# A change to a kernel

A Trainium2 kernel in raw Bass. Each change is traced through the code before it is run; then its result is given, and at the end why.

## The inputs

From the reference program:

~~~python
kernel_name = 'mk_conv_seq_d2_conv_nhwc384_r4_8acd6d'
~~~

The reference program's inputs, by name, type and shape:

~~~text
x: float32 [16, 16, 16, 96]
L0_conv_n1_g: float32 [96]
L0_conv_n1_b: float32 [96]
L0_conv_w_in: float32 [96, 192]
L0_conv_b_in: float32 [192]
L0_conv_k_conv: float32 [3, 3, 1, 192]
L0_conv_on_g: float32 [192]
L0_conv_on_b: float32 [192]
L0_conv_w_out: float32 [192, 96]
L0_conv_b_out: float32 [96]
L0_conv_n2_g: float32 [96]
L0_conv_n2_b: float32 [96]
L0_conv_w1: float32 [96, 384]
L0_conv_b1: float32 [384]
L0_conv_w2: float32 [384, 96]
L0_conv_b2: float32 [96]
L1_conv_norm1_scale: float32 [96]
L1_conv_norm1_bias: float32 [96]
L1_conv_Wu: float32 [96, 96]
L1_conv_bu: float32 [96]
L1_conv_Wg: float32 [96, 96]
L1_conv_bg: float32 [96]
L1_conv_A: float32 [96, 96]
L1_conv_norm2_scale: float32 [96]
L1_conv_norm2_bias: float32 [96]
L1_conv_mlp_w1: float32 [96, 384]
L1_conv_mlp_b1: float32 [384]
L1_conv_mlp_w2: float32 [384, 96]
L1_conv_mlp_b2: float32 [96]
~~~

## The kernel

This version passes the check below. Parts that the changes do not touch are left out, as marked.

~~~python
from contextlib import ExitStack
import concourse.bass as bass
from concourse import mybir
F32 = mybir.dt.float32
F32R = mybir.dt.float32r
ALU = mybir.AluOpType
ACT = mybir.ActivationFunctionType
IMAGES, SIDE, D = 16, 16, 96
INNER, HIDDEN, STEPS = 2 * D, 4 * D, 8
DECAY, GAIN = 0.6, 0.4
P = 128
TOKENS = SIDE * SIDE
TILES = IMAGES // 2
TILE = 2 * TOKENS
CHUNKS = TILE // P
# ... lines 16 to 42 left out
def tile_known(t):
    return not isinstance(t, int) or 0 <= t < TILES
# ... lines 45 to 48 left out
def wait(engine, sem, count):
    if not isinstance(count, int) or count > 0:
        engine.wait_ge(sem, count)
def build(nc, x, cols_d, rows_d, w0_d, w1_d, mix_d, ident_d, out):
    x_d = x.rearrange("(t i p) f -> t p i f", i=2, p=P)
    out_d = out.rearrange("(t i p) f -> t p i f", i=2, p=P)
    with ExitStack() as ctx:
        def sb(name, cols, dt=F32, rows=P):
            return ctx.enter_context(nc.sbuf_tensor(name, [rows, cols], dt))
# ... lines 58 to 60 left out
        pM = ctx.enter_context(nc.psum_tensor("pM", [P, 2 * BANK], F32))
        bank = {b: ctx.enter_context(nc.psum_tensor(f"bank{b}", [P, 512], F32)) for b in (0, 1, 4, 5)}
        bank[2], bank[3] = pA[:, 0:BANK], pA[:, BANK:2 * BANK]
        bank[6], bank[7] = pM[:, 0:BANK], pM[:, BANK:2 * BANK]
        pB = bank[1]
        cols = sb("cols", len(COLS))
        rows = sb("rows", 3 * D)
        w0 = sb("w0", 1248)
        w1 = sb("w1", 960)
        mix = sb("mix", 2 * TOKENS)
        ident = sb("ident", P)
        ones = sb("ones", P)
        onbA, onbB = sb("onbA", P), sb("onbB", P)
        p_first, diag = sb("p_first", AT_B + IMG + ROW + 2), sb("diag", 9 * P)
        w1_f, m1_f, ug_f = sb("w1_f", 384), sb("m1_f", 384), sb("ug_f", 2 * D)
        lhs_w, lhs_bA, lhs_bB = sb("lhs_w", D + 1), sb("lhs_bA", D + 1), sb("lhs_bB", D + 1)
        wi_f = sb("wi_f", 384)
        wi_h, w1_h, m1_h, ug_h = (sb(n, c, F32R) for n, c in (
            ("wi_h", 384), ("w1_h", 384), ("m1_h", 384), ("ug_h", 2 * D)))
        wi_l, w1_l, m1_l, ug_l = (sb(n, c, F32R) for n, c in (
            ("wi_l", 384), ("w1_l", 384), ("m1_l", 384), ("ug_l", 2 * D)))
        woA_f, woB_f = sb("woA_f", D), sb("woB_f", D)
        woA, woBB = sb("woA", D), sb("woBB", 2 * D)
        woB0, woB1 = woBB[:, 0:D], woBB[:, D:2 * D]
        a_half, lhs_ug, lhs_m1 = sb("a_half", D), sb("lhs_ug", D), sb("lhs_m1", D)
        bias = sb("bias", 16)
        brow, brow_p, wo_mean = sb("brow", D), sb("brow_p", D), sb("wo_mean", D)
        B = {n: bias[:, k:k + 1] for k, n in enumerate(
            ["b1_0", "b1_1", "b1_2", "m1_0", "m1_1", "m1_2", "u", "g", "u_neg_half", "g_half"])}
        def col(name, n=P):
            k = COLS.index(name)
            return cols[0:n, k:k + 1]
        x_all = sb("x_all", TILES * CHUNKS * D)
        st1, var1, rs1 = sb("st1", 12), sb("var1", 4), sb("rs1", 4)
        st2, var2, rs2, ng2 = sb("st2", 12), sb("var2", 4), sb("rs2", 4), sb("ng2", 4)
        stm, varm, rsm = sb("stm", 12), sb("varm", 4), sb("rsm", 4)
        st3, var3, rs3 = sb("st3", 12), sb("var3", 4), sb("rs3", 4)
        st4, var4, rs4 = sb("st4", 12), sb("var4", 4), sb("rs4", 4)
        power, minus = (sb(n, 4) for n in ("power", "minus"))
        xn1, xn2, xn3, xn4 = (sb(f"xn{k}", CHUNKS * D) for k in (1, 2, 3, 4))
        xc1, xc2 = (sb(f"xc{k}", TILE) for k in (1, 2))
        xh1, xh2, xh3, xh4 = (sb(f"xh{k}", TILE, F32R) for k in (1, 2, 3, 4))
        xl1, xl2, xl3, xl4 = (sb(f"xl{k}", TILE, F32R) for k in (1, 2, 3, 4))
        cA = [sb(f"cA{k}", (2 * SIDE + 1) * SIDE) for k in range(2)]
        cB = [sb(f"cB{k}", TOKENS) for k in range(2)]
        local = sb("local", 2 * 2 * INNER)
# ... lines 107 to 112 stand in the diff
        h8 = sb("h8", TILE)
        x4, x4b, y = sb("x4", CHUNKS * D), sb("x4b", CHUNKS * D), sb("y", CHUNKS * D)
        hid1 = sb("hid1", HJ * TILE)
        s = {n: sem(n) for n in (
            "cols_loaded", "ident_loaded", "w_in_loaded", "rows_loaded", "w0_loaded", "w0_rest_loaded", "mix_loaded",
            "w1_loaded", "ones_set", "pads_zero", "x_rows_set", "p_zero", "lhs_ready", "lhs_psum", "wi_ready",
            "onb_ready", "wo_psum", "wo_copied", "wo_ready", "brow_ready", "w1_high", "w1_low",
            "x_ones", "trx_first", "p_first_psum", "tap0_first", "conv_first",
            "lhs1_ready", "diag_act", "diag_dve", "diag_pool", "first_b_psum", "first_b_ready", "l1_psum", "l1_copied", "prep_high", "prep_low",
            "x_even_loaded", "x_odd_loaded", "bn1_step", "var1_ready", "ln1_step", "xn1_ready", "trx_done", "x1_split", "x1_lo",
# ... lines 123 to 129 stand in the diff
            "hid1_psum", "gelu1_done", "m2_done", "y_ready", "y_stored")}
        block = ctx.enter_context(nc.Block())
        def x_tile(t):
            return x_all[:, bass.ts(t, CHUNKS * D)]
        def x_landed(t):
            return s[("x_even_loaded", "x_odd_loaded")[t % 2]], 16 * (t // 2) + 16
        def half(h):
            return slice(h * TOKENS, (h + 1) * TOKENS)
        def rec(k, h):
            return bank[REC_BANK[2 * h + k % 2]][0:D, 0:TOKENS]
        def run(engine, body0, body1, turn, head=lambda i: None):
            for i in range(-2, 3):
                body0(i)
            for i in range(3, TILES - 2):
                body0(i)
            for i in range(TILES - 2, TILES + 1):
                body0(i)
                head(i)
            turn()
            body1(1)
            body1(2)
            for i in range(3, TILES - 2):
                body1(i)
            for i in range(TILES - 2, TILES + 2):
                body1(i)
        def mix_first(g):
            return g in (0, TILES - 2)
        def ln2_bank(t):
            return bank[1 if t >= TILES - 2 else 0]
        def w_out_bank(t):
            return bank[1 if t >= TILES - 1 else 0]
        def m1_bank(t, j):
            return bank[(M1_LAST if is_last(t) else M1_BANK)[j]]
        def last_bank(h):
            return bank[(T_BANK, 5)[h]]
        def x4_count(t):
            return t + 2 if is_last(t) else t + 1
        def chunks(h):
            return slice(2 * h * D, 2 * (h + 1) * D)
        def gu_bank(t):
            return (2, 3) if peeled(t, 0) else M1_BANK[1:]
# ... lines 171 to 198 left out
        def _(sp):
            def load_x(t):
                if t >= 2:
                    sp.wait_ge(*x_landed(t - 2))
                sp.dma_start(x_tile(t).rearrange("p (i f) -> p i f", i=2), x_d[t]).then_inc(x_landed(t)[0], 16)
# ... lines 204 to 224 left out
        def _(pool):
# ... lines 226 to 232 left out
            ones_row = ones[D:D + 1, :].unsqueeze(1).broadcast_to([1, CHUNKS, P])
# ... lines 234 to 244 left out
            def normalize(xn, v, ng, rs, ready):
                for k in range(CHUNKS):
                    pool.tensor_scalar(xn[:, k * D:(k + 1) * D], v[:, k * D:(k + 1) * D], ng[:, k:k + 1],
                                       rs[:, k:k + 1], ALU.add, ALU.mult).then_inc(ready, 1)
            def add_row(res, v, row, ready):
                pool.tensor_tensor(res.rearrange("p (k c) -> p k c", c=D),
                                   v.rearrange("p (k c) -> p k c", c=D),
                                   row.unsqueeze(1).broadcast_to([P, CHUNKS, D]), ALU.add).then_inc(ready, 1)
            def setup_diag():
                pool.wait_ge(s["cols_loaded"], 16)
                pool.wait_ge(s["ident_loaded"], 16)
                for k in range(2 * DIAGS, 9):
                    pool.tensor_scalar(diag[:, k * P:(k + 1) * P], ident[:, :], col(f"kB{k}"), None, ALU.mult)\
                        .then_inc(s["diag_pool"], 1)
            def setup_wi_low():
                pool.wait_ge(s["wi_ready"], 2)
                pool.wait_ge(s["diag_pool"], 9 - 2 * DIAGS)
                pool.tensor_tensor(wi_l[0:D + 1, :], wi_f[0:D + 1, :], wi_h[0:D + 1, :].bitcast(F32), ALU.subtract)\
                    .then_inc(s["wi_ready"], 1)
                pool.wait_ge(s["wi_ready"], 3)
            def setup_lhs1():
                pool.wait_ge(s["cols_loaded"], 16)
                pool.wait_ge(s["ident_loaded"], 16)
                for lhs, name in ((lhs_ug, "s3"), (lhs_m1, "s4")):
                    pool.tensor_scalar(lhs[0:D, :], ident[0:D, 0:D], -1.0 / D, col(name, D), ALU.add, ALU.mult)\
                        .then_inc(s["lhs1_ready"], 1)
            def setup_w1_low():
                pool.wait_ge(s["w1_high"], 2)
                pool.tensor_tensor(w1_l[0:D, :], w1_f[0:D, :], w1_h[0:D, :].bitcast(F32), ALU.subtract)\
                    .then_inc(s["w1_low"], 1)
            def setup_w_out():
                pool.wait_ge(s["wo_copied"], WO_COPIES)
                pool.wait_ge(s["rows_loaded"], 16)
                pool.tensor_tensor(brow[:, :], brow_p[:, :], rows[:, 0:D], ALU.add).then_inc(s["brow_ready"], 1)
                pool.wait_ge(s["onb_ready"], 4)
                for k, (res, v, lo, hi) in enumerate(((woA, woA_f, 0, P), (woB0, woB_f, 0, HB),
                                                      (woB1, woB_f, HB, P))):
                    wait(pool, s["wo_ready"], k)
                    pool.tensor_tensor(res[lo:hi, :], v[lo:hi, :], wo_mean[lo:hi, :], ALU.add)\
                        .then_inc(s["wo_ready"], 1)
                pool.wait_ge(s["wo_ready"], 3)
            def setup2():
                for count, low, v, high in ((3, ug_l, ug_f, ug_h), (4, m1_l, m1_f, m1_h)):
                    pool.wait_ge(s["prep_high"], count)
# ... lines 289 to 295 stand in the diff
                    inverse_std(rs1, var1, s["ln1_step"])
                if peeled(i, 1):
                    ln1_std()
                if tile_known(f) and not peeled(f, 0):
                    pool.wait_ge(s["x1_split"], 2 * f + 2)
                    wait(pool, s["p_psum"], 2 * f)
                    split_low(xl1, xc1, xh1).then_inc(s["x1_lo"], 1)
                if peeled(i, 0):
                    setup_lhs1()
                if tile_known(g):
                    pool.wait_ge(s["x2_split"], 2 * g + 2)
                    wait(pool, s["hid_psum"], 3 * g)
                    split_low(xl2, xc2, xh2).then_inc(s["x2_lo"], 1)
                if tile_known(g):
                    add_row(x_tile(g), x2[:, :], rows[:, D:2 * D], s["x2b_ready"])
                if tile_known(n) and not peeled(i, 1):
                    ln1_std()
                if peeled(i, -1):
                    setup_diag()
                    setup_wi_low()
                if tile_known(m):
                    pool.wait_ge(s["varm_ready"], m + 1)
                    inverse_std(rsm, varm, s["lnm_step"])
                    if peeled(i, 1):
# ... lines 320 to 325 stand in the diff
                    wait(pool, s["tr2_done"], m)
                    pool.wait_ge(s["ln2_step"], 2 * m + 2)
                if tile_known(m):
                    normalize(xn2, x2, ng2, rs2, s["xn2_ready"])
                if tile_known(c):
                    pool.wait_ge(*x_landed(c))
                    if peeled(i, 0):
                        setup_w_out()
                        pool.wait_ge(s["brow_ready"], 1)
                    wait(pool, s["x2_ready"], 4 * c)
                    add_row(xb[:, :], x_tile(c), brow[:, :], s["xb_ready"])
            def ln3_std(n):
                if tile_known(n):
                    pool.wait_ge(s["var3_ready"], n + 1)
                    wait(pool, s["xn3_ready"], 4 * n)
                    inverse_std(rs3, var3, s["ln3_step"])
            def add_q(c, k):
                if tile_known(c):
                    pool.wait_ge(s["q_ready"], QS * c + 2 * k + 1)
                    wait(pool, s["hs_step"], 2 * c + k // 2)
                    pool.tensor_tensor(hs[c % 2][0:D, :], hs[c % 2][0:D, :], moved(c, k)[0:D, :], ALU.add)\
                        .then_inc(s["hs_step"], 1)
            def head(i):
                if i == TILES - 2:
                    ln3_std(0)
                if i == TILES - 1:
                    ln3_std(1)
            def turn():
                add_q(0, 1)
                add_q(0, 3)
                body0(TILES + 1)
                ln3_std(2)
            def body1(i):
                n, c, m = i + 2, i, i - 1
                if tile_known(m):
                    pool.wait_ge(s["var4_ready"], m + 1)
                    wait(pool, s["xn4_ready"], 4 * m)
                    inverse_std(rs4, var4, s["ln4_step"])
                add_q(c, 1)
                add_q(c, 3)
# ... lines 366 to 372 left out
        def _(act):
            act.dma_start(cols[:, :], cols_d).then_inc(s["cols_loaded"], 16)
            act.dma_start(ident[:, :], ident_d).then_inc(s["ident_loaded"], 16)
            def split_high(xc, xh, src, done):
                act.activation(xc, src, ACT.Copy).then_inc(done, 1)
                act.activation(xh, src, ACT.Copy).then_inc(done, 1)
            def w0s(name, n=P):
                return w0[0:n, W0[name][0]:W0[name][1]]
            def setup_diag():
                act.wait_ge(s["cols_loaded"], 16)
                act.wait_ge(s["ident_loaded"], 16)
                for k in range(DIAGS):
                    act.activation(diag[:, k * P:(k + 1) * P], ident[:, :], ACT.Copy, scale=col(f"kB{k}"))\
                       .then_inc(s["diag_act"], 1)
            def setup_wi_high():
                act.wait_ge(s["wi_ready"], 1)
                act.activation(wi_h[0:D + 1, :], wi_f[0:D + 1, :], ACT.Copy).then_inc(s["wi_ready"], 1)
            def setup_on():
                act.wait_ge(s["cols_loaded"], 16)
                act.wait_ge(s["ones_set"], 1)
                for res, name in ((onbA, "on_bA"), (onbB, "on_bB")):
                    act.activation(res[:, :], ones[:, :], ACT.Copy, scale=col(name)).then_inc(s["onb_ready"], 1)
                act.wait_ge(s["w0_loaded"], 16)
                for res, w, name in ((woA_f, "w_outA", "on_gA"), (woB_f, "w_outB", "on_gB")):
                    act.activation(res[:, :], w0s(w), ACT.Copy, scale=col(name)).then_inc(s["onb_ready"], 1)
            def setup_w1():
                act.wait_ge(s["w0_rest_loaded"], 16)
                act.activation(w1_f[0:D, :], w0s("w1", D), ACT.Copy, scale=col("n2_g", D)).then_inc(s["w1_high"], 1)
                act.wait_ge(s["w1_high"], 1)
                act.activation(w1_h[0:D, :], w1_f[0:D, :], ACT.Copy).then_inc(s["w1_high"], 1)
            def setup_w_out():
                act.wait_ge(s["wo_psum"], 1)
                act.activation(brow_p[:, :], bank[0][:, P:P + D], ACT.Copy).then_inc(s["wo_copied"], 1)
                act.activation(wo_mean[:, :], bank[0][:, P + D:P + 2 * D], ACT.Copy, scale=-1.0 / INNER)\
# ... lines 407 to 410 left out
            def setup1():
                act.wait_ge(s["w1_loaded"], 16)
                act.activation(a_half[0:D, :], w1[0:D, W1["A"][0]:W1["A"][1]], ACT.Copy, scale=0.5)\
# ... lines 414 to 421 left out
                act.activation(ug_f[0:D, :], bank[6][0:D, 0:2 * D], ACT.Copy).then_inc(s["l1_copied"], 1)
            def setup_m1():
                act.wait_ge(s["l1_psum"], 2)
                act.activation(m1_f[0:D, :], bank[7][0:D, 0:384], ACT.Copy).then_inc(s["l1_copied"], 1)
            def setup2():
                act.wait_ge(s["l1_copied"], L1_COPIES)
                for name, source, scale in (("u_neg_half", "u", -0.5), ("g_half", "g", 0.5)):
                    act.activation(B[name][0:D], B[source][0:D], ACT.Copy, scale=scale)\
                       .then_inc(s["prep_high"], 1)
                act.activation(ug_h[0:D, :], ug_f[0:D, :], ACT.Copy).then_inc(s["prep_high"], 1)
                act.activation(m1_h[0:D, :], m1_f[0:D, :], ACT.Copy).then_inc(s["prep_high"], 1)
            def gelu0(g, banks, parts=range(HJ)):
                if 0 in parts:
                    wait(act, s["w2_done"], g)
                for j in parts:
                    act.wait_ge(s["hid_psum"], 3 * g + j + 1)
                    act.activation(hid[:, j * TILE:(j + 1) * TILE], bank[banks[j]][:, :], ACT.Gelu,
                                   bias=B[f"b1_{j}"]).then_inc(s["gelu_done"], 1)
            def split3(f):
                if tile_known(f):
# ... lines 442 to 444 left out
                    act.activation(xh3[0:D, :], bank[T_BANK][0:D, :], ACT.Copy).then_inc(s["x3_split"], 1)
            def normalize1(n):
# ... lines 447 to 451 left out
                xt = x_tile(n)
                for k in range(2 if peeled(n, 0) else CHUNKS):
                    act.activation(xn1[:, k * D:(k + 1) * D], xt[:, k * D:(k + 1) * D], ACT.Copy,
                                   scale=rs1[:, k:k + 1]).then_inc(s["xn1_ready"], 1)
            def first_taps(f, groups=(0, 1)):
                if not tile_known(f):
                    return
                for grp in groups:
                    acc, src = tap_views(f, 0)[grp]
                    if peeled(f, 0) and grp == 0:
                        for h, psum, done in ((0, "p_first_psum", "tap0_first"), (1, "p_psum", "tap0_done")):
                            acc, src = first_views((0, 8)[h], h)
                            act.wait_ge(s[psum], 1)
                            act.activation(acc, src, ACT.Copy, scale=col(("kA0", "kA8")[h])).then_inc(s[done], 1)
                        continue
                    act.wait_ge(s["p_psum"], 2 * f + 1 + grp)
                    if peeled(f, 0) and grp == 1:
                        act.activation(p_first[:, :], pB[:, 0:p_first.shape[1]], ACT.Copy)\
# ... lines 470 to 472 left out
                    act.activation(acc, src, ACT.Copy, scale=col(("kA0", "kB0")[grp]))\
                       .then_inc(s["tap0_done"], 1)
            def body0(i):
                n, f, m, g = i + 2, i + 1, i - 1, i - 2
                if tile_known(m):
                    for k in range(2):
                        if k == 0:
                            act.wait_ge(s["cT_done"], 2 * m + 2)
                            wait(act, s["mix_done"], 2 * m)
                        act.activation(local[:, k * 384:(k + 1) * 384], bank[4 + k][:, 0:384],
                                       ACT.Copy).then_inc(s["local_ready"], 1)
                if peeled(i, TILES):
                    split3(0)
                def split1():
                    if peeled(f, 0):
                        for h, moved_in in ((0, "trx_first"), (1, "trx_done")):
                            act.wait_ge(s[moved_in], 1)
                            act.activation(xc1[0:D, half(h)].rearrange("c (p a) -> c a p", a=2), first_image(h),
                                           ACT.Copy).then_inc(s["x1_split"], 1)
                        return
                    act.wait_ge(s["trx_done"], f + 1)
                    wait(act, s["x1_lo"], f - 1)
                    wait(act, s["p_psum"], 2 * f)
                    split_high(scan_order(xc1), scan_order(xh1), scan_psum(), s["x1_split"])
                if peeled(i, 1):
                    normalize1(2)
                    setup_w_out()
                elif tile_known(f):
                    split1()
                if peeled(i, 2):
                    setup1()
                    setup_m1()
                def split2():
                    act.wait_ge(s["tr2_done"], g + 1)
                    wait(act, s["x2_lo"], g)
                    wait(act, s["hid_psum"], 3 * g)
                    split_high(xc2[0:D, :], xh2[0:D, :], ln2_bank(g)[0:D, :], s["x2_split"])
                if tile_known(g) and not mix_first(g):
                    split2()
                if tile_known(m):
                    wait(act, s["mtr_done"], m)
                    wait(act, s["varm_ready"], m)
                    for a in range(2):
                        act.wait_ge(s["mix_done"], 2 * m + a + 1)
                        act.activation(mixed[:, a * 384:(a + 1) * 384], bank[4 + a][:, 0:384],
# ... lines 518 to 523 stand in the diff
                    act.wait_ge(s["mtr_done"], m + 1)
                    wait(act, s["wout_done"], m)
                    act.activation(mcA[:, :], bank[4][:, :], ACT.Copy).then_inc(s["mc_ready"], 1)
                    act.activation(mcB[:, :], bank[5][:, 0:TOKENS], ACT.Copy).then_inc(s["mc_ready"], 1)
                first_w_in = peeled(i, -1)
                if first_w_in:
                    first_taps(f)
                    normalize1(n)
                    setup_wi_high()
                if peeled(i, 0):
                    setup_on()
                if peeled(i, 1):
                    setup_w1()
                if peeled(i, 3):
                    setup2()
                if peeled(i, TILES):
                    evac_gu(0)
                    normalize3(1)
                if tile_known(g) and not is_last(g):
                    gelu0(g, (6, 7, 6), (0, 1))
                if peeled(i, -2):
                    setup_diag()
                if not peeled(i, 0) and not first_w_in:
                    normalize1(n)
                if tile_known(g) and not is_last(g):
                    gelu0(g, (6, 7, 6), (2,))
                if not first_w_in:
                    if peeled(i, 0):
                        act.wait_ge(s["first_b_psum"], 1)
                        act.activation(cB[0][:, :], bank[4][:, 0:TOKENS], ACT.Copy).then_inc(s["first_b_ready"], 1)
                    first_taps(f)
                if peeled(i, TILES - 1):
                    normalize3(0)
            def evac_gu(c):
                if tile_known(c):
                    g_bank, u_bank = gu_bank(c)
                    act.wait_ge(s["gu_psum"], 2 * c + 1)
                    wait(act, s["q_ready"], QS * (c - 1))
                    act.activation(th[c % 2][0:D, :], bank[g_bank][0:D, :], ACT.Tanh, bias=B["g_half"][0:D],
                                   scale=0.5).then_inc(s["gu_ready"], 1)
                    act.wait_ge(s["gu_psum"], 2 * c + 2)
                    act.activation(nu[c % 2][0:D, :], bank[u_bank][0:D, :], ACT.Identity,
                                   bias=B["u_neg_half"][0:D], scale=-0.5).then_inc(s["gu_ready"], 1)
            def scale_rows(xn, v, rs, ready, which=range(CHUNKS)):
                for k in which:
                    act.activation(xn[:, k * D:(k + 1) * D], v[:, k * D:(k + 1) * D], ACT.Copy,
                                   scale=rs[:, k:k + 1]).then_inc(ready, 1)
            def normalize3(f):
                if tile_known(f):
                    act.wait_ge(s["ln3_step"], f + 1)
                    act.wait_ge(s["x3_ready"], f + 1)
                    wait(act, s["tr3_done"], f)
                    scale_rows(xn3, x_tile(f), rs3, s["xn3_ready"])
            def normalize4(m):
                if tile_known(m):
# ... lines 579 to 581 left out
                    scale_rows(xn4, x4, rs4, s["xn4_ready"], range(2) if is_last(m) else range(CHUNKS))
# ... lines 583 to 585 left out
            def body1(i):
# ... lines 587 to 605 left out
                if is_last(m):
                    wait(act, s["x4_lo"], m)
                    wait(act, s["hid1_psum"], 3 * m)
                    for h in range(2):
                        act.wait_ge(s["tr4_done"], m + 1 + h)
                        act.activation(xh4[0:D, half(h)], last_bank(h)[0:D, half(0)], ACT.Copy)\
                           .then_inc(s["x4_split"], 1)
                elif tile_known(m):
# ... lines 614 to 616 left out
                    act.activation(xh4[0:D, :], bank[T_BANK][0:D, :], ACT.Copy).then_inc(s["x4_split"], 1)
            act.preload_act_table(ACT.Gelu)
            act.wait_ge(s["ones_set"], 1)
            act.activation(xc1[D:D + 1, :].rearrange("p (k c) -> p k c", c=P),
                           ones[D:D + 1, :].unsqueeze(1).broadcast_to([1, CHUNKS, P]), ACT.Copy)\
               .then_inc(s["x_ones"], 1)
            run(act, body0, body1, turn)
        @block.vector
        def _(dve):
            def pairs(v):
                return [v[:, 2 * a * D:2 * (a + 1) * D].rearrange("p (j c) -> p c j", j=2) for a in range(2)]
            def stats(st, var, sources, width, eps, step, ready, t, between=lambda a: None):
                for a, v in enumerate(sources):
                    dve.bn_stats(st[:, 6 * a:6 * a + 6], v).then_inc(step, 1)
                between(0)
                dve.wait_ge(step, 2 * t + 2)
                between(1)
                dve.tensor_scalar(var[:, :], st[:, 2:12:3], 1.0 / width, eps, ALU.mult, ALU.add).then_inc(ready, 1)
            def setup_p():
                for p in (bank[2], bank[3], pB, bank[6], bank[7]):
                    dve.memset(p[:, :], 0.0).then_inc(s["p_zero"], 1)
            def setup_lhs():
                dve.wait_ge(s["cols_loaded"], 16)
                dve.wait_ge(s["ident_loaded"], 16)
                dve.tensor_scalar(lhs_w[0:D, 0:D], ident[0:D, 0:D], -1.0 / D, col("n1_g", D),
                                  ALU.add, ALU.mult).then_inc(s["lhs_ready"], 1)
                dve.tensor_copy(lhs_w[0:D, D:D + 1], col("n1_b", D)).then_inc(s["lhs_ready"], 1)
                dve.wait_ge(s["pads_zero"], 2)
                dve.tensor_copy(lhs_bA[:, D:D + 1], col("b_inA")).then_inc(s["lhs_ready"], 1)
                dve.tensor_copy(lhs_bB[:, D:D + 1], col("b_inB")).then_inc(s["lhs_ready"], 1)
            def setup_diag():
                for k in range(DIAGS, 2 * DIAGS):
                    dve.tensor_scalar(diag[:, k * P:(k + 1) * P], ident[:, :], col(f"kB{k}"), None, ALU.mult)\
                       .then_inc(s["diag_dve"], 1)
            def first_normalize():
                dve.wait_ge(s["ln1_step"], 1)
                for k in (2, 3):
                    dve.tensor_scalar(xn1[:, k * D:(k + 1) * D], x_all[:, k * D:(k + 1) * D], rs1[:, k:k + 1], None,
                                      ALU.mult).then_inc(s["xn1_ready"], 1)
            def setup_w_in():
                dve.wait_ge(s["lhs_psum"], 1)
                dve.tensor_copy(wi_f[0:D + 1, :], bank[5][0:D + 1, 0:384]).then_inc(s["wi_ready"], 1)
            def first_tap(h, k, ready, count, done):
                acc, src = first_views(k, h)
                dve.wait_ge(s[ready], count)
                dve.scalar_tensor_tensor(out=acc, in0=src, scalar=col(f"kA{k}"), in1=acc,
# ... lines 663 to 668 stand in the diff
                dve.wait_ge(s["x3_ready"], n + 1)
                wait(dve, s["ln3_step"], n)
                stats(st3, var3, pairs(x_tile(n)), D, EPS1, s["bn3_step"], s["var3_ready"], n, between)
            def ln3_low(f):
                if tile_known(f):
                    dve.wait_ge(s["x3_split"], f + 1)
                    wait(dve, s["gu_psum"], 2 * f)
                    dve.tensor_tensor(xl3[0:D, :], bank[T_BANK][0:D, :], xh3[0:D, :].bitcast(F32), ALU.subtract)\
                       .then_inc(s["x3_lo"], 1)
            def ln4_last(m):
                dve.wait_ge(s["ln4_step"], m + 1)
                dve.wait_ge(s["tr4_done"], m)
                for k in (2, 3):
                    dve.tensor_scalar(xn4[:, k * D:(k + 1) * D], x4[:, k * D:(k + 1) * D], rs4[:, k:k + 1], None,
                                      ALU.mult).then_inc(s["xn4_ready"], 1)
                wait(dve, s["hid1_psum"], 3 * m)
                for h in range(2):
                    dve.wait_ge(s["x4_split"], m + 1 + h)
                    dve.tensor_tensor(xl4[0:D, half(h)], last_bank(h)[0:D, half(0)], xh4[0:D, half(h)].bitcast(F32),
                                      ALU.subtract).then_inc(s["x4_lo"], 1)
            def ln4_low(m):
                if tile_known(m) and not is_last(m):
                    dve.wait_ge(s["x4_split"], m + 1)
                    wait(dve, s["hid1_psum"], 3 * m)
                    dve.tensor_tensor(xl4[0:D, :], bank[T_BANK][0:D, :], xh4[0:D, :].bitcast(F32), ALU.subtract)\
                       .then_inc(s["x4_lo"], 1)
            def head(i):
                if i == TILES - 2:
                    ln3_stats(0)
                if i == TILES - 1:
                    ln3_stats(1)
            def body0(i):
                n, c, m, e = i + 2, i, i - 1, i - 3
                def tap(k, groups=(0, 1)):
                    if not tile_known(c):
                        return
                    for grp in groups:
                        if peeled(c, 0) and grp == 1:
                            continue
                        acc, src = tap_views(c, k)[grp]
                        if peeled(c, 0) and k == 2:
                            dve.wait_ge(s["conv_first"], 1)
                        if k == 1:
                            dve.wait_ge(s["tap0_done"], 2 * c + 1 + grp)
                        else:
                            dve.wait_ge(s["conv_step"], conv_count(c, k - 1, grp))
                        dve.scalar_tensor_tensor(out=acc, in0=src, scalar=col(f"k{'AB'[grp]}{k}"), in1=acc,
                                                 op0=ALU.mult, op1=ALU.add).then_inc(s["conv_step"], 1)
                if peeled(i, -2):
                    setup_p()
                if peeled(i, -1):
                    setup_lhs()
                def ln1_stats(between=lambda grp: None):
                    dve.wait_ge(*x_landed(n))
                    wait(dve, s["ln1_step"], n)
                    stats(st1, var1, pairs(x_tile(n)), D, EPS0, s["bn1_step"], s["var1_ready"], n, between)
                if peeled(i, -1):
                    setup_diag()
                    first_normalize()
                    setup_w_in()
                    ln1_stats()
                elif peeled(i, 0):
                    first_tap(0, 1, "tap0_first", 1, "conv_first")
                    first_tap(1, 1, "tap0_done", 1, "conv_step")
                elif tile_known(n):
                    ln1_stats(lambda grp: tap(1, [grp]))
                else:
# ... lines 736 to 743 stand in the diff
                if peeled(i, 0):
                    ln1_stats()
                tap(5)
                def mixed_stats(a):
                    if tile_known(m):
                        dve.wait_ge(s["mixed_ready"], 2 * m + a + 1)
                        if a == 0:
                            wait(dve, s["lnm_step"], m)
                        dve.bn_stats(stm[:, 6 * a:6 * a + 6],
                                     mixed[:, a * 2 * INNER:(a + 1) * 2 * INNER].rearrange("p (j c) -> p c j", j=2))\
                           .then_inc(s["bnm_step"], 1)
                mixed_stats(0)
                tap(6)
                mixed_stats(1)
                tap(7, [0])
                if tile_known(m):
                    dve.wait_ge(s["bnm_step"], 2 * m + 2)
                    dve.tensor_scalar(varm[:, :], stm[:, 2:12:3], 1.0 / INNER, EPS0, ALU.mult, ALU.add)\
                       .then_inc(s["varm_ready"], 1)
                tap(7, [1])
                if peeled(c, 0):
                    first_tap(0, 8, "conv_step", 7, "conv_first")
                    first_tap(1, 0, "conv_step", 7, "conv_step")
                else:
                    tap(8)
                if peeled(i, TILES):
                    first_h(0)
                if tile_known(m):
                    dve.wait_ge(s["xb_ready"], m + 1)
                    dve.wait_ge(s["lnm_step"], m + 1)
                    wait(dve, s["xn2_ready"], 4 * m)
                    wait(dve, s["x2b_ready"], m)
                    dve.wait_ge(s["wout_done"], m + 1)
                    for k in range(CHUNKS):
                        at = 2 * (k % 2) + k // 2
                        dve.scalar_tensor_tensor(out=x2[:, k * D:(k + 1) * D], in0=w_out_bank(m)[:, k * D:(k + 1) * D],
                                                 scalar=rsm[:, at:at + 1], in1=xb[:, k * D:(k + 1) * D],
                                                 op0=ALU.mult, op1=ALU.add).then_inc(s["x2_ready"], 1)
                    wait(dve, s["ln2_step"], 2 * m)
                    dve.wait_ge(s["x2_ready"], 4 * m + 4)
                    stats(st2, var2, pairs(x2), D, EPS0, s["bn2_step"], s["var2_ready"], m)
            def step(c, k, halves=(0, 1)):
                if tile_known(c):
                    if k in (0, 2) and 0 in halves:
                        wait(dve, s["hs_step"], 2 * c - 1 + k // 2)
                    for h in halves:
                        dve.wait_ge(s["step_done"], HALF_STEPS * c + 2 * k + h + 1)
                        dve.scalar_tensor_tensor(out=moved(c, k + 1)[0:D, half(h)], in0=th[c % 2][0:D, half(h)],
                                                 scalar=1.0, in1=step_bank(k, h), op0=ALU.add, op1=ALU.mult)\
                           .then_inc(s["q_ready"], 1)
            def first_h(c):
                dve.wait_ge(s["gu_ready"], 2 * c + 2)
                wait(dve, s["h8_ready"], 2 * (c - 1))
                dve.scalar_tensor_tensor(out=hs[c % 2][0:D, :], in0=th[c % 2][0:D, :], scalar=-1.0,
                                         in1=nu[c % 2][0:D, :], op0=ALU.add, op1=ALU.mult).then_inc(s["q_ready"], 1)
            def last_h(c):
                wait(dve, s["trh_done"], c)
                dve.wait_ge(s["hs_step"], 2 * c + 2)
                for h in range(2):
                    dve.wait_ge(s["q_ready"], QS * c + QS - 1 + h)
                    dve.tensor_tensor(h8[0:D, half(h)], hs[c % 2][0:D, half(h)], q[c % 2][0:D, half(h)], ALU.add)\
                       .then_inc(s["h8_ready"], 1)
            def turn():
# ... lines 807 to 810 left out
                residual3(TILES - 2, bank[7])
# ... lines 812 to 814 left out
            def body1(i):
# ... lines 816 to 818 left out
                if is_last(m):
# ... lines 820 to 822 left out
                    for h in range(2):
                        dve.wait_ge(s["trh_done"], m + 1 + h)
                        dve.tensor_tensor(x4[:, chunks(h)], last_bank(h)[:, 0:2 * D], x_tile(m)[:, chunks(h)], ALU.add)\
# ... lines 826 to 829 left out
                    dve.tensor_scalar(var4[:, :], st4[:, 2:12:3], 1.0 / D, EPS1, ALU.mult, ALU.add)\
                       .then_inc(s["var4_ready"], 1)
                    ln4_last(m)
                elif tile_known(m):
# ... lines 834 to 836 left out
                    dve.tensor_tensor(x4[:, :], bank[T_BANK][:, 0:384], x_tile(m), ALU.add)\
# ... lines 838 to 851 left out
                if peeled(c, 1):
                    residual3(TILES - 1, bank[V_BANK])
                if is_last(g):
                    dve.wait_ge(s["x4b_ready"], g + 1)
                    wait(dve, s["y_stored"], 16 * g)
                    for h in range(2):
                        dve.wait_ge(s["m2_done"], g + 1 + h)
                        dve.tensor_tensor(y[:, chunks(h)], bank[(V_BANK, 7)[h]][:, 0:2 * D], x4b[:, chunks(h)], ALU.add)\
                           .then_inc(s["y_ready"], 1)
                elif tile_known(g):
# ... lines 862 to 864 left out
                    dve.tensor_tensor(y[:, :], bank[V_BANK][:, 0:384], x4b[:, :], ALU.add)\
# ... lines 866 to 873 left out
        def _(pe):
# ... lines 875 to 933 left out
            def transposes(dst, src, done):
                for k in range(CHUNKS):
# ... lines 936 to 946 left out
            def mlp1(g, j, psum):
                if j == 0:
                    pe.wait_ge(s["x2_lo"], g + 1)
                    pe.wait_ge(s["x2_split"], 2 * g + 2)
                    wait(pe, s["gelu_done"], 3 * g)
                w = slice(P * j, P * (j + 1))
                three_passes(psum[:, :], w1_h[0:D, w], w1_l[0:D, w], xh2[0:D, :], xl2[0:D, :])\
                    .then_inc(s["hid_psum"], 1)
            def mlp2(e, j, psum):
                pe.wait_ge(s["gelu_done"], 3 * e + max(j + 1, 2))
                for k in range(CHUNKS):
# ... lines 958 to 961 left out
                if j == HJ - 1:
                    last.then_inc(s["w2_done"], 1)
# ... lines 964 to 1042 left out
            def body0(i):
# ... lines 1044 to 1065 left out
                def ln1_transposes():
# ... lines 1067 to 1071 left out
                    if peeled(f, 0):
                        pe.wait_ge(s["ident_loaded"], 16)
                        for k in range(CHUNKS):
# ... lines 1075 to 1087 left out
                    ln1_transposes()
                if peeled(i, 2):
                    setup1()
                    setup2()
                if tile_known(e):
                    mlp2(e, 1, bank[7])
                    mlp2(e, 2, bank[7])
                if peeled(i, TILES):
                    ln3_transposes(0)
                if tile_known(g) and not mix_first(g):
                    ln2_transposes(g)
                if tile_known(m):
                    pe.wait_ge(s["local_ready"], 2 * m + 2)
                    if peeled(i, 1):
                        pe.wait_ge(s["mix_loaded"], 16)
                    for a in range(2):
                        for k in range(2):
                            last = pe.matmul(bank[4 + a][:, 0:384],
                                             mix[:, k * TOKENS + a * P:k * TOKENS + (a + 1) * P],
                                             local[:, k * 384:(k + 1) * 384], start=(k == 0), stop=(k == 1))
                        last.then_inc(s["mix_done"], 1)
                if peeled(i, 1):
                    ln1_transposes()
                if mix_first(g):
                    ln2_transposes(g)
                mlp1_now = tile_known(g) and not is_last(g)
                if mlp1_now and not mix_first(g):
                    mlp1(g, 0, bank[6])
                if tile_known(m):
                    pe.wait_ge(s["mixed_ready"], 2 * m + 2)
                    for im in range(2):
                        for a in range(2):
                            src = mixed[:, a * 384 + 2 * P * im:a * 384 + 2 * P * im + P]
                            k = 2 * im + a
                            pe.transpose(bank[4][:, k * P:(k + 1) * P], src, ident[:, :])
                    for a in range(2):
                        last = pe.transpose(bank[5][:, a * P:(a + 1) * P], mixed[:, a * 384 + P:a * 384 + 2 * P],
                                            ident[:, :])
                    last.then_inc(s["mtr_done"], 1)
                if peeled(i, TILES):
# ... lines 1128 to 1134 stand in the diff
                    if peeled(m, 0):
                        pe.wait_ge(s["wo_ready"], 3)
                        pe.wait_ge(s["x1_split"], 6)
                    wait(pe, s["x2_split"], 2 * m)
                    for k in range(CHUNKS):
                        pe.matmul(w_out_bank(m)[:, k * D:(k + 1) * D], mcA[:, k * P:(k + 1) * P], woA[:, :],
                                  start=(k == 0), stop=False, skip_group_check=True)
                    pe.wait_ge(s["mc_ready"], 2 * m + 2)
                    for a in range(2):
                        pair = w_out_bank(m)[:, 0:384].rearrange("p (i a c) -> p a i c", i=2, a=2)[:, a]
                        last = pe.matmul(pair, mcB[:, a * P:(a + 1) * P], woBB[:, :], start=False, stop=True,
                                         skip_group_check=True)
                    last.then_inc(s["wout_done"], 1)
                if mix_first(g):
                    if peeled(g, 0):
                        pe.wait_ge(s["w1_high"], 2)
# ... lines 1151 to 1157 stand in the diff
                    mlp1(g, 2, bank[6])
                if peeled(f, 0):
                    first_w_in()
                elif tile_known(f):
                    if f == 1:
                        keep_warm(1, bank[5])
                    w_in_a(f)
                    w_in_b(f)
            def turn():
                last = TILES - 1
                rec_step(0, 0)
                mlp2(last - 1, 0, bank[7])
                rec_step(0, 1)
                mlp2(last - 1, 1, bank[7])
                rec_step(0, 2)
                ln3_transposes(1)
                rec_step(0, 3)
                ln2_transposes(last)
                rec_step(0, 4)
                mlp2(last - 1, 2, bank[7])
                rec_step(0, 5)
                pe.wait_ge(s["x3_ready"], last)
                gu(1, 0)
                rec_step(0, 6)
                pe.wait_ge(s["x2_split"], 2 * TILES)
                gu(1, 1)
            def ln4_transposes(m):
                pe.wait_ge(s["xn4_ready"], 4 * m + 4)
                pe.wait_ge(s["x4_ready"], x4_count(m))
                if tile_known(m + 2):
                    pe.wait_ge(s["x3_lo"], m + 3)
                if is_last(m):
                    for k in range(CHUNKS):
                        last = pe.transpose(last_bank(k // 2)[0:D, (k % 2) * P:(k % 2 + 1) * P],
                                            xn4[:, k * D:(k + 1) * D], ident[:, :])
                        if k % 2 == 1:
                            last.then_inc(s["tr4_done"], 1)
                else:
                    transposes(bank[T_BANK], xn4, s["tr4_done"])
            def body1(i):
                f, c, m, g = i + 1, i, i - 1, i - 2
                def m1(j):
# ... lines 1200 to 1203 left out
                    if tile_known(g):
                        if j == 0 and is_last(g):
                            pe.wait_ge(s["x4_split"], TILES + 1)
                        elif j == 0:
                            pe.wait_ge(s["x4_lo"], g + 1)
                            if peeled(g, 0):
                                pe.wait_ge(s["x3_ready"], TILES)
# ... lines 1211 to 1215 left out
                def m2(j):
                    if peeled(c, 1):
                        mlp2(TILES - 1, j, bank[V_BANK])
                    if is_last(g):
# ... lines 1220 to 1222 left out
                        for k in range(CHUNKS):
# ... lines 1224 to 1229 left out
                    elif tile_known(g):
                        pe.wait_ge(s["gelu1_done"], 3 * g + j + 1)
                        for k in range(CHUNKS):
# ... lines 1233 to 1239 left out
                if is_last(m):
                    wait(pe, s["x4_lo"], m)
                    for k in range(CHUNKS):
# ... lines 1243 to 1248 left out
                elif tile_known(m):
                    wait(pe, s["x4_lo"], m)
                    for k in range(CHUNKS):
# ... lines 1252 to 1333 left out
~~~

## The check

Each version is built for the chip and then run in the instruction-level simulator with its race detector on. The run must end, and the outputs must be finite and agree with the reference within bounds. A version can fail by a data race, a semaphore race, a deadlock, NaN or inf, wrong values, a read of memory that it has not written, or a refusal by the build. The simulator fills memory that was never written with NaN and refuses most reads of bytes that still belong to an earlier tile.

## Change 1, to the kernel above

~~~diff
--- before.py
+++ after.py
@@ -107,6 +107,7 @@
         mixed = sb("mixed", 2 * 2 * INNER)
         mcA, mcB = sb("mcA", TILE), sb("mcB", TOKENS)
         xb, x2 = sb("xb", CHUNKS * D), sb("x2", CHUNKS * D)
+        xr = sb("xr", CHUNKS * D)
         hid = sb("hid", HJ * TILE)
         th, nu, hs, q = ([sb(f"{n}{k}", TILE) for k in range(2)] for n in ("th", "nu", "hs", "q"))
         q_one, q_three = sb("q_one", TILE), sb("q_three", TILE)
@@ -123,7 +124,7 @@
             "p_psum", "tap0_done", "conv_step", "cT_done", "local_ready", "mix_done", "mixed_ready",
             "bnm_step", "varm_ready", "lnm_step", "mtr_done", "mc_ready", "wout_done", "xb_ready", "x2_ready",
             "bn2_step", "var2_ready", "ln2_step", "xn2_ready", "x2b_ready", "tr2_done", "x2_split", "x2_lo",
-            "hid_psum", "gelu_done", "w2_done", "x3_ready",
+            "hid_psum", "gelu_done", "w2_done", "xr_ready", "x3_ready",
             "bn3_step", "var3_ready", "ln3_step", "xn3_ready", "tr3_done", "x3_split", "x3_lo", "gu_psum",
             "gu_ready", "step_done", "q_ready", "hs_step", "h8_ready", "trh_done", "x4_ready",
             "bn4_step", "var4_ready", "ln4_step", "xn4_ready", "x4b_ready", "tr4_done", "x4_split", "x4_lo",
@@ -289,7 +290,7 @@
                     pool.tensor_tensor(low[0:D, :], v[0:D, :], high[0:D, :].bitcast(F32), ALU.subtract)\
                         .then_inc(s["prep_low"], 1)
             def body0(i):
-                n, f, c, m, g = i + 2, i + 1, i, i - 1, i - 2
+                n, f, c, m, g, e = i + 2, i + 1, i, i - 1, i - 2, i - 3
                 def ln1_std():
                     pool.wait_ge(s["var1_ready"], n + 1)
                     wait(pool, s["xn1_ready"], 4 * n)
@@ -320,6 +321,10 @@
                         setup_w1_low()
                     if peeled(i, 3):
                         setup2()
+                    if tile_known(e):
+                        pool.wait_ge(s["xr_ready"], e + 1)
+                        pool.wait_ge(s["x2b_ready"], e + 1)
+                        pool.tensor_tensor(x_tile(e), xr[:, :], x_tile(e), ALU.add).then_inc(s["x3_ready"], 1)
                     pool.wait_ge(s["var2_ready"], m + 1)
                     minus_mean(ng2, st2, s["ln2_step"])
                     inverse_std(rs2, var2, s["ln2_step"])
@@ -518,6 +523,10 @@
                                        ACT.Copy).then_inc(s["mixed_ready"], 1)
                 if peeled(i, 1):
                     split1()
+                if tile_known(i - 3):
+                    act.wait_ge(s["w2_done"], i - 2)
+                    wait(act, s["x3_ready"], i - 3)
+                    act.activation(xr[:, :], bank[7][:, 0:384], ACT.Copy).then_inc(s["xr_ready"], 1)
                 if mix_first(g):
                     split2()
                 if tile_known(m):
@@ -663,6 +672,7 @@
                                          op0=ALU.mult, op1=ALU.add).then_inc(s[done], 1)
             def residual3(e, psum):
                 dve.wait_ge(s["x2b_ready"], e + 1)
+                dve.wait_ge(s["x3_ready"], e)
                 dve.wait_ge(s["w2_done"], e + 1)
                 dve.tensor_tensor(x_tile(e), psum[:, 0:384], x_tile(e), ALU.add).then_inc(s["x3_ready"], 1)
             def ln3_stats(n, between=lambda h: None):
@@ -736,8 +746,6 @@
                     tap(1)
                 tap(2)
                 tap(3)
-                if tile_known(e):
-                    residual3(e, bank[7])
                 if peeled(i, TILES):
                     ln3_low(0)
                 tap(4)
@@ -1128,7 +1136,7 @@
                     gu(0, 0)
                     gu(0, 1)
                 if mlp1_now and not mix_first(g):
-                    wait(pe, s["x3_ready"], g)
+                    wait(pe, s["xr_ready"], g)
                     mlp1(g, 1, bank[7])
                 if tile_known(m):
                     pe.wait_ge(s["mc_ready"], 2 * m + 1)
@@ -1151,7 +1159,7 @@
                         pe.wait_ge(s["w1_low"], 1)
                         pe.wait_ge(s["l1_copied"], L1_COPIES)
                     mlp1(g, 0, bank[6])
-                    wait(pe, s["x3_ready"], g)
+                    wait(pe, s["xr_ready"], g)
                     mlp1(g, 1, bank[7])
                 if mlp1_now:
                     pe.wait_ge(s["gelu_done"], 3 * g + 1)
~~~

### Trace

1. The diff, hunk by hunk.
- SBUF tensor `xr`, 384 fp32 columns (1536 bytes per partition).
- New semaphore `xr_ready`.
- Pool `body0` gains `e = i - 3`.
- Pool gains `x_tile(e) = xr + x_tile(e)`, incrementing `x3_ready`.
- ACT `body0` gains a copy of `bank[7][:, 0:384]` to `xr`, incrementing `xr_ready`.
- `residual3` on DVE gains a wait on `x3_ready`.
- DVE `body0` loses `residual3(e, bank[7])`.
- PE, twice: the wait before `mlp1(g, 1, bank[7])` moves from `x3_ready` to `xr_ready`.

2. Space and operands. `CHUNKS` is 4 and D is 96, so `xr` grows each partition by 1536 bytes; a full total cannot be formed. `x_all` is 8*384*4 = 12288 bytes and a `TILE` tensor is 2048, so growth is small. ACT may read PSUM and write SBUF. Pool reads `xr` and `x_tile(e)`, both in SBUF, which respects the Trainium skill's rule (PSUM page) that GpSimd cannot touch PSUM.

3. Steady loop, i = 3. PE runs `mlp2(0, 1)` and `mlp2(0, 2)`, raising `w2_done` to 1. ACT waits `w2_done >= i - 2 = 1`, and `wait(act, s["x3_ready"], 0)` vanishes. The copy raises `xr_ready` to 1. PE then waits `xr_ready >= g = 1` before overwriting bank 7 with `mlp1(1, 1)`. At i = 5 the numbers are `w2_done >= 3`, `x3_ready >= 2`, and PE waits `xr_ready >= 3`. At i = 8 ACT waits `w2_done >= 6` and `x3_ready >= 5`, and PE waits `xr_ready >= 6` on the `mix_first(6)` path. Bank 7 reuse is closed in these trips.

4. Is `xr` reused safely? Pool reads it after `xr_ready >= e + 1`, and the next ACT copy waits for `x3_ready` at e, meaning every earlier Pool add has completed. The reader is covered. `x_tile(e)` was last written by Pool's own `add_row(x_tile(g)...)` one trip earlier, and `pool.wait_ge(s["x2b_ready"], e + 1)` covers the cross-instruction dependency.

5. Can the loop deadlock? In trip i ACT needs `w2_done`, issued by PE ahead of the mix matmuls, and the Pool add of trip i - 1. That add needs `varm_ready` for m = i - 2 and the previous `xr_ready`, both from trip i - 1. PE waits on `xr_ready` only after the mixed transposes, whose `mixed_ready` ACT supplied before the new copy. No cycle shows here.

6. Who increments `x3_ready`? Pool's block sits inside `if tile_known(m)`. It runs for i = 3..8, e = 0..5, giving counts 1..6. Pool's `turn` calls `body0(TILES + 1)`: i = 9, m = 8, not known, so tile 6 is skipped there. DVE then runs `residual3(6, bank[7])`, waiting `x3_ready >= 6`, and `residual3(7, ...)`, waiting `>= 7`. The increments are ordered, so the semaphore is unambiguous.

7. Does ACT skip tile 6 likewise? Its guard is `if tile_known(i - 3):` at body level, without `tile_known(m)`. `run` gives i up to 8, where i - 3 = 5. For i = 9 the guard would hold, with tile 6. ACT's `turn`, lines 583 to 585, is left out. The printed code still bears on this: `x2_split` must reach 16, since PE in `turn` waits `pe.wait_ge(s["x2_split"], 2 * TILES)` and Pool's `body0(9)` waits `2 * g + 2 = 16`. `split2` is local to ACT's `body0` and handles g = i - 2; tile 7 needs i = 9. In the printed ACT code only that call would produce the last two increments. A separate copy in lines 587 to 605 cannot be excluded, but the structure points to `body0(TILES + 1)` on ACT too.

8. Follow i = 9 on ACT. Most blocks are off because m and f are unknown. `split2()` for tile 7 runs after `ln2_transposes(last)`. The new block then waits `w2_done >= 7` and `x3_ready >= 6`, copies bank 7 to `xr` and raises `xr_ready` to 7. Nothing printed consumes count 7. `w2_done = 7` comes from `mlp2(last - 1, 2, bank[7])` in PE's `turn`.

9. What orders that read of bank 7 against others? DVE's `residual3(TILES - 2, bank[7])` waits `x2b_ready >= 7`, `x3_ready >= 6`, `w2_done >= 7`. The same PE completion can release both engines, and neither waits on the other. The PSUM page of the Trainium skill counts reads against reads from two engines on one bank and quadrant as a collision. So ACT and DVE can overlap on all four quadrants of bank 7.

10. Is the next writer held as well? After `mlp2(6, 2)` PE runs `rec_step(0, 5)`, then `pe.wait_ge(s["x3_ready"], last)` with last = 7, then `gu(1, 0)`. Count 7 is DVE's increment and says nothing about ACT's read. `gu_bank(1)` is `M1_BANK[1:]`, whose values are left out; that wait before `gu(1, 0)` fits a bank 7 reuse. If so, PE can write while ACT still reads, since no printed PE wait asks for `xr_ready >= 7`.

11. Would i = 9 hang first? PE reaches `mlp2(6, 2)` through `gelu_done >= 21`, given by ACT at i = 8, and through recurrence steps on DVE. Pool's `body0(9)` waits for `x2_split = 16`, which ACT supplies before its new wait, and Pool's `add_q(0, 1)` and `add_q(0, 3)` stand before that call. Parts of DVE's `turn` are left out, but no printed line makes a cycle.

12. Weighing. Trips 3 to 8 are sound. The riskiest new access is ACT's copy of bank 7 for tile 6 at i = 9, a redundant read unordered with DVE's read and with the later PE reuse of the bank. The values would stay right, since that `xr` is not used. The forecast is a race on bank 7, resting on the inferred ACT call of `body0(9)`; without that call the version would be expected to pass.

Verdict before the run: it fails with a data race (chance of passing: 17 in 100).

### Result

The version failed with a data race.

~~~text
PsumBankConflict: PSUM bank conflict (core 0): Activation READ(pM) and the earlier DVE READ(pM) both use PSUM bank 3, partitions 0-31, and nothing orders them: the earlier instruction is DVE instruction #261 and engine Activation is only synchronized with DVE instructions through #257.
Prior Instruction I-1654 : DVE TensorTensor wait:S[w2_done]>=7 out=[dt.float32@x_all_set+2304:[[3072, 128], [1, 384]]] in=[dt.float32@pM_set+512:[[1024, 128], [1, 384]], dt.float32@x_all_set+2304:[[3072, 128], [1, 384]]] op=AluOpType.add  update:S[x3_ready]++1
Current Instruction I-878 : ACT Activation wait:S[x3_ready]>=6 out=[dt.float32@xr_set:[[384, 128], [1, 384]]] in=[dt.float32@pM_set+512:[[1024, 128], [1, 384]], 0, 1, 0] func=ActivationFunctionType.Copy  update:S[xr_ready]++1
Prior Instruction Traceback:
  File 
~~~

## Trying a fix

Step 9 found it: I-878, ACT's tile 6 copy waiting `x3_ready` >= 6, and I-1654, DVE's `residual3` waiting `w2_done` >= 7, both read pM+512 (`bank[7]`, the message's bank 3). ACT's guard lacks the `tile_known(m)` that excludes tile 6 on Pool.

~~~diff
--- before.py
+++ after.py
@@ -524,5 +524,5 @@
                 if peeled(i, 1):
                     split1()
-                if tile_known(i - 3):
+                if tile_known(m) and tile_known(i - 3):
                     act.wait_ge(s["w2_done"], i - 2)
                     wait(act, s["x3_ready"], i - 3)
~~~

ACT now copies exactly tiles 0 to 5, which Pool adds; DVE alone reads `bank[7]` for tiles 6 and 7's residuals where printed. The highest `xr_ready` count awaited is 6, so the lost seventh increment starves nobody. No space is added. A later hidden fault in the turn remains possible, but Pool's six increments precede DVE's waits for 6 and 7, so passing is likely. Chance of passing: 88 in 100.

The patched version passed the check.

The run confirms that the ACT guard alone ends the conflict; the patched version was not run on a chip. The patch cures the fault and gives up only a copy that nothing printed uses. The forecast's `bank[7]` "for tiles 6 and 7's residuals" is not what is printed for tile 7: its call is `residual3(TILES - 1, bank[V_BANK])`, and the value of `V_BANK` is left out.

## Why change 1 failed

The rule is in both the message and the Trainium skill's PSUM page, which counts two engines reading one bank and quadrant at once as a collision: error 1004 and mostly wrong data for the readers. Before the change DVE alone evacuated the residual from this bank, so engine order kept those reads apart. A chip would be harmed whenever the reads overlap, since DVE's read feeds the residual (not run).

The trace in hindsight. The trace's forecast was right. Steps 7 to 9 decided it: ACT's guard at i - 3 = 6, the extra copy, and the missing order between the two readers. One claim is false, in step 12, and is taken up below.

Step 7 inferred ACT's `body0(9)` from left-out lines; the printed `S[x3_ready]>=6` on I-878 is the wait of i = 9 and settles it. Step 10's race with PE rested on the left-out `M1_BANK` and on the left-out waits of `gu`; the message does not report it, so it stays open. The patched version cannot have it, because the late ACT read is gone. Step 12's claim that values stay right because `xr` is unused is false for a chip: by the PSUM page, colliding reads can corrupt DVE's own data.

To carry over. When an evacuation moves to another engine's pipelined loop body, run that body's drain trips, including calls from `turn`, and check that its guard excludes tiles that another path already evacuates, or that a wait orders the two reads. Two unordered PSUM reads by ACT and DVE of one bank in the same quadrant are already a fault.
